# Product-key selection path: scores and indices paired together in PSUM, softmax normalisation moved to the gathered key/value copy

A Trainium2 kernel in raw Bass, reviewed for correctness before it was run.

## The reference

~~~python
import numpy as np
import jax
import jax.numpy as jnp
def _softmax(x, axis=-1):
    return jax.nn.softmax(x, axis=axis)
def _gelu(x):
    return jax.nn.gelu(x, approximate=True)
def _silu(x):
    return jax.nn.silu(x)
def _sigmoid(x):
    return jax.nn.sigmoid(x)
def _layernorm(x, axis=-1, eps=1e-05):
    m = jnp.mean(x, axis=axis, keepdims=True)
    v = jnp.var(x, axis=axis, keepdims=True)
    return (x - m) / jnp.sqrt(v + eps)
def _scatter_add(tgt, idx, src, axis=0):
    return tgt.at[idx].add(src)
def _segment_sum(src, seg, n):
    return jax.ops.segment_sum(src, seg, n)
kernel_name = 'mk_adj_ffn_d1_adj_r2_e08331'
def setup_inputs(seed: int=0):
    np.random.seed(seed)
    _w = jnp.asarray
    def _rec_inputs():
        import jax
        import jax.numpy as jnp
        _gk = jax.random.key(seed)
        x = -0.0002928 + 1 * jax.random.normal(jax.random.fold_in(_gk, 1), (16, 512, 128), jnp.float32)
        _a = jax.random.bernoulli(jax.random.fold_in(_gk, 2), 0.0078125, (16, 512, 512))
        _a = jnp.logical_or(_a, jnp.swapaxes(_a, -1, -2))
        _a = jnp.logical_or(_a, jnp.eye(512, dtype=bool))
        adj = _a.astype(jnp.int32)
        return (x, adj)
    x, adj = _rec_inputs()
    def _L0_gnn_setup():
        import jax, jax.numpy as jnp
        import numpy as np
        key = jax.random.key(seed)
        k1, k2, k3, k4 = jax.random.split(key, 4)
        B, N, F, U = (8, 1024, 128, 128)
        x = jax.random.normal(k1, (B, N, F), dtype=jnp.float32)
        adj = jax.random.randint(k2, (B, N, N), 0, 2, dtype=jnp.int32)
        W_msg = jax.random.normal(k3, (F, U), dtype=jnp.float32) / np.sqrt(F)
        W_upd = jax.random.normal(k4, (F, U), dtype=jnp.float32) / np.sqrt(F)
        bias = jnp.zeros((U,), dtype=jnp.float32)
        return {'x': x, 'adj': adj, 'W_msg': W_msg, 'W_upd': W_upd, 'bias': bias}
    _L0_gnn_all = _L0_gnn_setup()
    _L0_gnn_in = {k: v for k, v in _L0_gnn_all.items() if k in ('W_msg', 'W_upd', 'bias')}
    del _L0_gnn_all
    def _L0_ffn_setup():
        import jax, jax.numpy as jnp
        import numpy as np
        DIM = 128
        HEADS = 8
        NUM_KEYS = 128
        NUM_KV = NUM_KEYS ** 2
        PK_TOPK = 16
        FINAL_TOPK = 16
        DIM_KEY = DIM // 2
        P = 2
        def _pk(x, Wq_pk, pk_keys):
            b, n, _ = x.shape
            q = (x @ Wq_pk).reshape(b, n, P, HEADS, DIM_KEY).transpose(2, 0, 1, 3, 4)
            sim = jnp.einsum('pbnhd,pkhd->pbnhk', q, pk_keys)
            scores, idx = jax.lax.top_k(sim, PK_TOPK)
            idx0 = idx[0]
            idx1 = idx[1] * NUM_KEYS
            index = (idx0[..., :, None] + idx1[..., None, :]).reshape(b, n, HEADS, PK_TOPK * PK_TOPK)
            score = (scores[0][..., :, None] + scores[1][..., None, :]).reshape(b, n, HEADS, PK_TOPK * PK_TOPK)
            final_scores, pk_idx = jax.lax.top_k(score, FINAL_TOPK)
            final_indices = jnp.take_along_axis(index, pk_idx, axis=-1)
            final_scores = jax.nn.softmax(final_scores, axis=-1)
            return (final_scores, final_indices)
        key = jax.random.key(seed)
        ks = jax.random.split(key, 7)
        b, n = (2, 512)
        std = 0.02
        x = jax.random.normal(ks[0], (b, n, DIM), dtype=jnp.float32)
        Wq_pk = jax.random.normal(ks[1], (DIM, P * HEADS * DIM_KEY), dtype=jnp.float32) * std
        pk_keys = jax.random.normal(ks[2], (P, NUM_KEYS, HEADS, DIM_KEY), dtype=jnp.float32) * std
        Wq = jax.random.normal(ks[3], (DIM, HEADS * DIM), dtype=jnp.float32) * std
        keys_table = jax.random.normal(ks[4], (NUM_KV * HEADS, DIM), dtype=jnp.float32) * std
        values_table = jax.random.normal(ks[5], (NUM_KV * HEADS, DIM), dtype=jnp.float32) * std
        Wo = jax.random.normal(ks[6], (DIM * HEADS, DIM), dtype=jnp.float32) * std
        return {'x': x, 'Wq_pk': Wq_pk, 'pk_keys': pk_keys, 'Wq': Wq, 'keys_table': keys_table, 'values_table': values_table, 'Wo': Wo}
    _L0_ffn_all = _L0_ffn_setup()
    _L0_ffn_in = {k: v for k, v in _L0_ffn_all.items() if k in ('Wq_pk', 'pk_keys', 'Wq', 'keys_table', 'values_table', 'Wo')}
    del _L0_ffn_all
    return {'x': x, 'adj': adj, 'L0_gnn_W_msg': _L0_gnn_in['W_msg'], 'L0_gnn_W_upd': _L0_gnn_in['W_upd'], 'L0_gnn_bias': _L0_gnn_in['bias'], 'L0_ffn_Wq_pk': _L0_ffn_in['Wq_pk'], 'L0_ffn_pk_keys': _L0_ffn_in['pk_keys'], 'L0_ffn_Wq': _L0_ffn_in['Wq'], 'L0_ffn_keys_table': _L0_ffn_in['keys_table'], 'L0_ffn_values_table': _L0_ffn_in['values_table'], 'L0_ffn_Wo': _L0_ffn_in['Wo']}
def reference(x, adj, L0_gnn_W_msg, L0_gnn_W_upd, L0_gnn_bias, L0_ffn_Wq_pk, L0_ffn_pk_keys, L0_ffn_Wq, L0_ffn_keys_table, L0_ffn_values_table, L0_ffn_Wo):
    import jax
    import jax.numpy as jnp
    def _L0_gnn_ref(x, adj, W_msg, W_upd, bias):
        import jax, jax.numpy as jnp
        import numpy as np
        a = adj.astype(x.dtype)
        h = jnp.einsum('bnf,fu->bnu', x, W_msg)
        msg_sum = jnp.einsum('bij,biu->bju', a, h)
        deg = jnp.sum(a, axis=1)
        messages = jnp.where(deg[..., None] > 0, msg_sum / jnp.maximum(deg, 1.0)[..., None], 0.0)
        out = jnp.einsum('bnf,fu->bnu', x, W_upd) + messages + bias
        return jax.nn.relu(out)
    def _L0_ffn_ref(x, Wq_pk, pk_keys, Wq, keys_table, values_table, Wo):
        import jax, jax.numpy as jnp
        import numpy as np
        DIM = 128
        HEADS = 8
        NUM_KEYS = 128
        NUM_KV = NUM_KEYS ** 2
        PK_TOPK = 16
        FINAL_TOPK = 16
        DIM_KEY = DIM // 2
        P = 2
        def _pk(x, Wq_pk, pk_keys):
            b, n, _ = x.shape
            q = (x @ Wq_pk).reshape(b, n, P, HEADS, DIM_KEY).transpose(2, 0, 1, 3, 4)
            sim = jnp.einsum('pbnhd,pkhd->pbnhk', q, pk_keys)
            scores, idx = jax.lax.top_k(sim, PK_TOPK)
            idx0 = idx[0]
            idx1 = idx[1] * NUM_KEYS
            index = (idx0[..., :, None] + idx1[..., None, :]).reshape(b, n, HEADS, PK_TOPK * PK_TOPK)
            score = (scores[0][..., :, None] + scores[1][..., None, :]).reshape(b, n, HEADS, PK_TOPK * PK_TOPK)
            final_scores, pk_idx = jax.lax.top_k(score, FINAL_TOPK)
            final_indices = jnp.take_along_axis(index, pk_idx, axis=-1)
            final_scores = jax.nn.softmax(final_scores, axis=-1)
            return (final_scores, final_indices)
        b, n, d = x.shape
        q = (x @ Wq).reshape(b, n, HEADS, DIM) * DIM ** (-0.5)
        kv_scores, indices = _pk(x, Wq_pk, pk_keys)
        offsets = jnp.arange(HEADS, dtype=indices.dtype) * NUM_KV
        ind = indices + offsets[None, None, :, None]
        k = jnp.einsum('bnhk,bnhkd->bnhd', kv_scores, keys_table[ind])
        v = jnp.einsum('bnhk,bnhkd->bnhd', kv_scores, values_table[ind])
        sim = jnp.einsum('bihd,bjhd->bhij', q, k)
        neg = -jnp.finfo(sim.dtype).max
        causal = jnp.tril(jnp.ones((n, n), dtype=bool))
        sim = jnp.where(causal, sim, neg)
        attn = jax.nn.softmax(sim, axis=-1)
        out = jnp.einsum('bhij,bjhd->bhid', attn, v)
        out = out.transpose(0, 2, 1, 3).reshape(b, n, HEADS * DIM)
        return out @ Wo
    x = x + _L0_gnn_ref(_layernorm(x, axis=-1), adj, L0_gnn_W_msg, L0_gnn_W_upd, L0_gnn_bias)
    x = x + _L0_ffn_ref(_layernorm(x, axis=-1), L0_ffn_Wq_pk, L0_ffn_pk_keys, L0_ffn_Wq, L0_ffn_keys_table, L0_ffn_values_table, L0_ffn_Wo)
    return x
_drawn_inputs = setup_inputs
def setup_inputs(seed=0):
    import zlib
    import numpy as np
    out = dict(_drawn_inputs(seed))
    spreads = {'L0_gnn_bias': (0.0, 0.1)}
    factors = {'L0_ffn_Wq_pk': 8.0,
     'L0_ffn_pk_keys': 8.0,
     'L0_ffn_Wq': 64.0,
     'L0_ffn_keys_table': 64.0,
     'L0_ffn_values_table': 8.0,
     'L0_ffn_Wo': 8.0}
    for name, (base, spread) in spreads.items():
        noise = np.random.default_rng([zlib.crc32(name.encode()), seed]).standard_normal(out[name].shape)
        drawn = base * np.exp(spread * noise) if base else spread * noise
        out[name] = jnp.asarray(drawn.astype(out[name].dtype))
    for name, factor in factors.items():
        out[name] = (out[name] * factor).astype(out[name].dtype)
    return out
~~~

## The kernel before

This version passed the check below.

Parts that the change does not touch are left out, as marked.

~~~python
from concourse import bass, mybir
from concourse.alu_op_type import AluOpType as ALU
F32 = mybir.dt.float32
BF16 = mybir.dt.bfloat16
U32 = mybir.dt.uint32
I32 = mybir.dt.int32
ACT = mybir.ActivationFunctionType
AX = mybir.AxisListType
P = 128
B, N, D = 16, 512, 128
T = N // P
H = 8
SIDES, NKEYS, DKEY = 2, 128, 64
TOPK = 16
ROWS = NKEYS * NKEYS
GH = H - 1
DENSE = H - 1
SLOTS = GH * T
TOKENS = P // TOPK
GATHERS = P // TOKENS
BANDS = 4
PER_BAND = GATHERS // BANDS
BAND = P // BANDS
HALF_PASSES = NKEYS // 2
PASSES = 2 * HALF_PASSES
CHUNK = 4
KEYS = 2 * CHUNK
CHUNKS = PASSES // CHUNK
ONE = (1, 1, 1, 1, 1)
SIX = (2, 1, 1, 1, 1)
FEW = (1, 1, 0, 0, 0)
NONE = (0, 0, 0, 0, 0)
MIDDLE = [ONE] + [FEW] * 2 + [ONE] * 12 + [FEW] * 2 + [ONE] * 11
ENDING = [SIX] + [FEW] * 2 + [SIX] * 12 + [FEW] * 2 + [SIX] * 2 + [ONE] * 6 + [NONE] * 3
OWN = {15: 0, 16: 1}
LEFT = {1: 2, 2: 3}
OWN_LAST = {15: 0, 16: 1, 25: 2, 26: 3}
PREP = {1: 0, 0: 20}
RUN = [TOPK // (i + 1) for i in range(TOPK)]
START = [sum(RUN[:i]) for i in range(TOPK)]
NCAND = sum(RUN)
GROUPS = []
for _i in range(TOPK):
    if GROUPS and RUN[GROUPS[-1][0]] == RUN[_i]:
        GROUPS[-1][1] += 1
    else:
        GROUPS.append([_i, 1])
PAIRS = [(0, 2), (2, 2)]
FIRST_TILES = [(0, 1), (1, 1), (2, 2)]
LOWEST = -3.4e38
EPS = 1e-5
SCALE = float(D) ** -0.5
def buf(h):
    return 2 if h == GH - 1 else h % 2
def got_no(n):
    return n % 3 if n < SLOTS - 1 else 1
def got_back(n):
    return next(d for d in range(1, 6) if got_no((n - d) % SLOTS) == got_no(n))
def attend_no(b, n, left, first, last):
    dense = set(OWN_LAST if last else OWN) | (set() if first else set(LEFT))
    place = n + len([m for m in dense if m < n]) + left
    return place if first else b * (SLOTS + T) + (place - 2)
def program(nc, x, adj, w_msg, w_upd, bias, wqpk_t, keys_t, wq, table, dense, wo, out):
    def sb(name, shape, dt=F32):
        return nc.alloc_sbuf_tensor(name, shape, dt)
    def pb(name):
        return nc.alloc_psum_tensor(name, [P, 512], F32)
    sem = nc.alloc_semaphore
    tab = [sb(f"tab{i}", [P, KEYS, 2 * D]) for i in range(2)]
    wqpk_sb = tab[0][0:DKEY, :, :].rearrange("p a d -> p (a d)")
    keys_sb = tab[1][0:DKEY, :, :].rearrange("p a d -> p (a d)")
    w_hu = sb("w_hu", [P, 2 * D])
    bias_all = sb("bias_all", [P, D])
    w_sim = sb("w_sim", [P, H * SIDES * NKEYS])
    wq_sb = sb("wq_sb", [P, H * D])
    wo_sb = sb("wo_sb", [P, H, D])
    ident = sb("ident", [P, P])
    ident_b = sb("ident_b", [P, P], BF16)
    mask = sb("mask", [P, N])
    group_of = sb("group_of", [P, GATHERS])
    token_of = sb("token_of", [P, TOKENS])
    band_mask = sb("band_mask", [P, PER_BAND, BAND])
    iota_i = sb("iota_i", [P, NKEYS], I32)
    iota_f = sb("iota_f", [P, NKEYS])
    x_in = sb("x_in", [P, T, D])
    adj_i = sb("adj_i", [P, T, N], I32)
    adj_f = sb("adj_f", [P, T, N])
    stats = sb("stats", [P, T, 6])
    meanvar = sb("meanvar", [P, T, 2])
    var = sb("var", [P, T])
    sd = sb("sd", [P, T])
    rstd = sb("rstd", [P, T])
    rstd2 = sb("rstd2", [P, T])
    xn = sb("xn", [P, T, D])
    xnT = xn[:, :, :].rearrange("p t d -> p (t d)")
    hu = sb("hu", [P, T, 2 * D + 1])
    deg = sb("deg", [P, T])
    degpos = sb("degpos", [P, T])
    x2 = sb("x2", [P, T, D])
    upd = x2
    x2nT = sb("x2nT", [P, N])
    sim = sb("sim", [P, T, SIDES * NKEYS])
    sim_rest = sb("sim_rest", [P, 2 * SIDES, NKEYS])
    top_v = sb("top_v", [P, T, SIDES, TOPK])
    top_i = sb("top_i", [P, T, SIDES, TOPK], U32)
    top_f = sb("top_f", [P, T, SIDES, TOPK])
    cand = sb("cand", [P, T, NCAND])
    cand_rest = sb("cand_rest", [P, T, NCAND])
    best = sb("best", [P, T, TOPK])
    place = sb("place", [P, T, TOPK], U32)
    onehot = sb("onehot", [P, 2, TOPK, NCAND])
    gap = sb("gap", [P, T, TOPK])
    wexp = sb("wexp", [P, T, TOPK])
    wsum = sb("wsum", [P, T])
    rows = sb("rows", [P, T * GATHERS], U32)
    spread = sb("spread", [P, T, GATHERS, BAND])
    chosen = sb("chosen", [P, 2, 2, TOPK])
    lifted = sb("lifted", [P, 2, 2, TOKENS, TOPK])
    qT = [sb(f"qT{i}", [P, N]) for i in range(3)]
    got = [sb(f"got{i}", [P, GATHERS, 2 * D]) for i in range(3)]
    kv = sb("kv", [P, T, 2 * D])
    keyT = sb("keyT", [P, N])
    neg = sb("neg", [P, N])
    neg_max = sb("neg_max", [P, 1])
    prob = sb("prob", [P, N])
    prob_sum = sb("prob_sum", [P, 1])
# ... lines 127 to 130 left out
    fin = sb("fin", [P, T, D])
    sim_d = sb("sim_d", [P, T, SIDES * NKEYS])
    top_v_d = sb("top_v_d", [P, 2, SIDES, TOPK])
    top_i_d = sb("top_i_d", [P, 2, SIDES, TOPK], U32)
    top_f_d = sb("top_f_d", [P, 2, SIDES, TOPK])
    cand_d = sb("cand_d", [P, 2, NCAND])
    rest_d = sb("rest_d", [P, 2, NCAND])
    left_d = sb("left_d", [P, 2, NCAND])
    taken_d = sb("taken_d", [P, 2, NCAND])
    best_d = sb("best_d", [P, 2, TOPK])
    gap_d = sb("gap_d", [P, 2, TOPK])
    wexp_d = sb("wexp_d", [P, 2, TOPK])
    z_inv = sb("z_inv", [P, T])
    put = sb("put", [P, 2, SIDES, TOPK])
    hits = sb("hits", [P, TOPK, NKEYS], BF16)
    count_sb = sb("count_sb", [P, 2, NKEYS])
    rank1 = sb("rank1", [P, T, NKEYS])
    shift1 = sb("shift1", [P, T, NKEYS])
    expo = [sb(f"expo{i}", [P, 4, NKEYS]) for i in range(2)]
    wide = [sb(f"wide{i}", [P, 4, NKEYS]) for i in range(2)]
    wideT = [sb(f"wideT{i}", [P, 4 * P]) for i in range(2)]
    kv_d = sb("kv_d", [P, T, 2 * D])
    keyT_d = sb("keyT_d", [P, N])
    qT_d = sb("qT_d", [P, N])
    front_ps = [pb("front_ps0"), pb("front_ps1")]
    comb_ps = pb("comb_ps")
    score_ps = pb("score_ps")
    probT_ps = pb("probT_ps")
    const_ps = pb("const_ps")
    dense_ps = pb("dense_ps")
    wideT_ps = pb("wideT_ps")
    keyT_ps = probT_ps[:, 0:P]
    proj_ps = probT_ps[:, 0:D]
    headT_ps = score_ps[:, 0:P]
    moved_ps = score_ps[:, 256:256 + 4 * GATHERS].rearrange("p (q g) -> p q g", q=4)
    sum_ps = comb_ps[:, 256:512].rearrange("p (i k) -> p i k", i=2)
    in_token_ps = const_ps[:, 0:TOKENS]
    iota_ps = const_ps[:, 16:16 + NCAND]
    cand_row = const_ps[:, 128:128 + 2 * NCAND].rearrange("p (t c) -> p t c", t=2)
    count_ps = const_ps[:, 256:512].rearrange("p (t k) -> p t k", t=2)
    fold_ps = [score_ps, probT_ps]
    gnn_loaded, keys_loaded, heads_loaded = sem("gnn_loaded"), sem("keys_loaded"), sem("heads_loaded")
    x_loaded, adj_loaded, out_stored = sem("x_loaded"), sem("adj_loaded"), sem("out_stored")
    tab_loaded = [sem(f"tab_loaded{i}") for i in range(2)]
    zeroed, consts = sem("zeroed"), sem("consts")
    fold_ready, fold_copied, ones_ready = sem("fold_ready"), sem("fold_copied"), sem("ones_ready")
    x_used, adj_cast = sem("x_used"), sem("adj_cast")
    var_ready, sd_ready = sem("var_ready"), sem("sd_ready")
    xn_ready, xnT_ready, xnT_copied = sem("xn_ready"), sem("xnT_ready"), sem("xnT_copied")
    hu_ready, hu_copied, msg_ready = sem("hu_ready"), sem("hu_copied"), sem("msg_ready")
    q_ready, q_copied = sem("q_ready"), sem("q_copied")
    sim_ready, sim_copied, sim_used = sem("sim_ready"), sem("sim_copied"), sem("sim_used")
    gap_ready, wexp_ready, rows_ready = sem("gap_ready"), sem("wexp_ready"), sem("rows_ready")
    lifted_ready, moved_ready, spread_ready = sem("lifted_ready"), sem("moved_ready"), sem("spread_ready")
    gathered = [sem(f"gathered{t}") for t in range(T)]
    gathered_end = [sem(f"gathered_end{i}") for i in range(PER_BAND)]
    combined, kv_copied = sem("combined"), sem("kv_copied")
    keyT_ready, keyT_copied = sem("keyT_ready"), sem("keyT_copied")
    scored, neg_ready, prob_ready = sem("scored"), sem("neg_ready"), sem("prob_ready")
    probT_ready, probT_copied = sem("probT_ready"), sem("probT_copied")
    headT_ready, headT_copied = sem("headT_ready"), sem("headT_copied")
    projected, added = sem("projected"), sem("added")
    fin_ready, fin_free = sem("fin_ready"), sem("fin_free")
    sim_d_ready, sim_d_copied = sem("sim_d_ready"), sem("sim_d_copied")
    q_d_ready, q_d_copied = sem("q_d_ready"), sem("q_d_copied")
    gap_d_ready, wexp_d_ready, z_ready, shift_ready = (
# ... lines 197 to 203 left out
    def past(n):
        return max(n, 0) if isinstance(n, int) else n
    def schedule(eng, first, batch):
        first()
# ... lines 208 to 214 left out
    def _(sp):
# ... lines 216 to 229 left out
        def first():
# ... lines 231 to 239 left out
            sp.sem_inc(fin_free, 1)
            sp.wait_ge(fold_copied, SIDES * H // 4)
        def batch(b, first=False, last=False):
            if not last:
# ... lines 244 to 255 left out
    def _(pool):
        pool.memset(ident[:, :], 0.0).then_inc(zeroed, 1)
        pool.memset(mask[:, :], 0.0).then_inc(zeroed, 1)
        pool.iota(iota_i[:, :], pattern=[[1, NKEYS]], base=0, channel_multiplier=0).then_inc(consts, 1)
        pool.wait_ge(zeroed, 2)
        pool.affine_select(out=ident[:, :], in_=ident[:, :], compare_op=ALU.not_equal, fill=1.0, base=0,
# ... lines 262 to 266 left out
        def batch(b, first=False, last=False):
            for n in range(SLOTS):
# ... lines 269 to 275 left out
                for c in range(PER_BAND):
                    for g in range(c, GATHERS, PER_BAND):
                        pool.indirect_dma_start(
                            out=got[got_no(n)][:, g, :], out_offset=None, in_=table,
                            in_offset=bass.IndirectOffsetOnAxis(
                                ap=rows[:, t * GATHERS + g:t * GATHERS + g + 1], axis=0),
                        ).then_inc(gathered_end[c] if last and n == SLOTS - 1 else gathered[t], 16)
        schedule(pool, first, batch)
    @block.tensor
    def _(pe):
        def fold():
            pe.wait_ge(keys_loaded, 2 * 16)
            for g in range(SIDES * H // 4):
# ... lines 289 to 294 left out
                last.then_inc(fold_ready, 1)
            pe.wait_ge(fold_copied, SIDES * H // 4)
        def transpose_xn(m):
            pe.wait_ge(xn_ready, m + 1)
# ... lines 299 to 348 left out
        def query_dense(b):
            pe.wait_ge(q_copied, b * GH + 2)
            pe.matmul(front_ps[0][:, :], wq_sb[:, DENSE * D:(DENSE + 1) * D], x2nT[:, :], start=True,
                      stop=True).then_inc(q_d_ready, 1)
# ... lines 353 to 374 left out
        def multiply(b, k):
# ... lines 376 to 390 left out
            mm.then_inc(dense_done, 1)
        def passes(b, k0, count, first):
            for k in range(k0, k0 + count):
                if k >= 2:
# ... lines 395 to 399 left out
        def key_transpose(a, t, src, copied, done):
            pe.wait_ge(copied, done)
            pe.wait_ge(added, a)
            pe.transpose(keyT_ps, src[:, t, 0:D], ident[:, :]).then_inc(keyT_ready, 1)
        def scores(a, t, queries, keys):
            pe.wait_ge(keyT_copied, a + 1)
# ... lines 406 to 447 left out
        def batch(b, first=False, last=False):
            plan = ENDING if last else MIDDLE
            k = 0
            for n in range(SLOTS):
# ... lines 452 to 454 left out
                if t == 0:
# ... lines 456 to 461 left out
                    if h == GH - 2 and not last:
                        pe.wait_ge(q_copied, b * GH + GH)
                        transpose_xn(b * 2 + 3)
                        front_dense(b + 1, 0, b * GH + (GH - 1))
# ... lines 466 to 471 left out
                if not end:
                    pe.wait_ge(gathered[t], s * (GATHERS * 16) + GATHERS * 16)
                pe.wait_ge(spread_ready, s * T + (T if t >= 2 else 2))
                pe.wait_ge(kv_copied, slot)
                sums = 4 + min(4, max(0, n - PREP[1] - 3)) + (0 if last else min(4, max(0, n - PREP[0] - 3)))
                pe.wait_ge(sum_taken, b * 8 + sums)
# ... lines 478 to 487 left out
                if n == 11 and not last:
                    pe.wait_ge(q_copied, b * GH + 4)
                    transpose_xn(b * 2 + 2)
                if n == 13 and not last:
                    pe.wait_ge(q_copied, b * GH + 5)
                    gnn_hu(b + 1)
                if n == 14 and not last:
# ... lines 495 to 534 left out
    def _(act):
        def copy(dst, src, scale=1.0):
            return act.activation(dst, src, ACT.Copy, scale=scale)
        def fold():
            for g in range(SIDES * H // 4):
                act.wait_ge(fold_ready, g + 1)
                copy(w_sim[:, g * 512:(g + 1) * 512], fold_ps[g % 2][:, :]).then_inc(fold_copied, 1)
        def root(m):
            act.wait_ge(var_ready, m + 1)
            act.activation(sd[:, :], var[:, :], ACT.Sqrt).then_inc(sd_ready, 1)
        def gnn_xnT(b):
            act.wait_ge(xnT_ready, b * 2 + 1)
            copy(xnT, front_ps[0][:, :]).then_inc(xnT_copied, 1)
        def gnn_adj(b):
            act.wait_ge(adj_loaded, b * 16 + 16)
            copy(adj_f[:, :, :], adj_i[:, :, :]).then_inc(adj_cast, 1)
        def gnn_hu(b):
            for i in range(2):
                act.wait_ge(hu_ready, b * 2 + i + 1)
                ps = front_ps[1 - i][:, :].rearrange("p (t c) -> p t c", t=2)
                copy(hu[:, 2 * i:2 * i + 2, 0:D], ps[:, :, 0:D])
                copy(hu[:, 2 * i:2 * i + 2, D + 1:], ps[:, :, D:2 * D]).then_inc(hu_copied, 1)
        def gnn_out(b):
            act.wait_ge(xnT_ready, b * 2 + 2)
            copy(x2nT[:, :], front_ps[0][:, :]).then_inc(xnT_copied, 1)
        def front(b, h):
            f = b * GH + h
            for i in range(2):
                act.wait_ge(sim_ready, f * 2 + i + 1)
                act.wait_ge(sim_used, past(f * T + (2 * i - 2)))
                copy(sim[:, 2 * i:2 * i + 2, :], front_ps[i][:, :]).then_inc(sim_copied, 1)
            act.wait_ge(q_ready, f + 1)
            copy(qT[buf(h)][:, :], front_ps[0][:, :], scale=SCALE).then_inc(q_copied, 1)
        def front_dense(b, half):
            act.wait_ge(sim_d_ready, b * 2 + (half + 1))
            copy(sim_d[:, 2 * half:2 * half + 2, :], front_ps[1][:, :]).then_inc(sim_d_copied, 1)
        def query_dense(b):
            act.wait_ge(q_d_ready, b + 1)
            copy(qT_d[:, :], front_ps[0][:, :], scale=SCALE).then_inc(q_d_copied, 1)
        def weights(m, t, nt):
            act.wait_ge(gap_ready, m + (t + nt))
            act.activation(wexp[:, t:t + nt, :], gap[:, t:t + nt, :], ACT.Exp).then_inc(wexp_ready, nt)
        def weights_dense(b, half):
            act.wait_ge(gap_d_ready, b * 2 + (half + 1))
            act.activation(wexp_d[:, :, :], gap_d[:, :, :], ACT.Exp).then_inc(wexp_d_ready, 1)
        def raise_(b, k):
            m = b * PASSES + k
            half = k // HALF_PASSES
            if k % HALF_PASSES == 0:
                act.wait_ge(shift_ready, b * 2 + (half + 1))
            act.wait_ge(wide_ready, past(m - 1))
            for u in range(2):
                for v in range(2):
                    key = (2 * k + u) % NKEYS
                    last = act.activation(expo[k % 2][:, 2 * u + v, :], sim_d[:, 2 * half + v, 0:NKEYS], ACT.Exp,
                                          bias=shift1[:, 2 * half + v, key:key + 1])
            last.then_inc(expo_ready, 1)
        def take_wideT(b, k):
            m = b * PASSES + k
            act.wait_ge(wideT_ready, m + 1)
            act.wait_ge(dense_done, past(m - 1))
            copy(wideT[k % 2][:, :], wideT_ps[:, :]).then_inc(wideT_copied, 1)
        def take_dense(b, half):
            act.wait_ge(dense_done, b * PASSES + (half + 1) * HALF_PASSES)
            act.wait_ge(z_ready, b * 2 + (half + 1))
            for v in range(2):
                t = 2 * half + v
                copy(kv_d[:, t, :], dense_ps[:, v * 2 * D:(v + 1) * 2 * D],
                     scale=z_inv[:, t:t + 1]).then_inc(kv_d_copied, 1)
        def passes(b, k0, count, first, last):
            for k in range(k0, k0 + count):
                if k == HALF_PASSES + 2:
# ... lines 607 to 618 left out
        def take_keyT(a, t, keys):
            act.wait_ge(keyT_ready, a + 1)
            copy(keys[:, t * P:(t + 1) * P], keyT_ps).then_inc(keyT_copied, 1)
        def exponent(a, t):
            act.wait_ge(neg_ready, a + 1)
            act.activation(prob[:, 0:(t + 1) * P], neg[:, 0:(t + 1) * P], ACT.Exp, bias=neg_max[:, :],
                           scale=-1.0, accum_out=prob_sum[:, :]).then_inc(prob_ready, 1)
        def take_probT(a, t):
            act.wait_ge(probT_ready, a + 1)
            copy(probT[:, 0:(t + 1) * P], probT_ps[:, 0:(t + 1) * P]).then_inc(probT_copied, 1)
        def take_headT(a):
            act.wait_ge(headT_ready, a + 1)
            copy(headT[:, :], headT_ps).then_inc(headT_copied, 1)
        def first():
            root(0)
# ... lines 634 to 647 left out
        def batch(b, first=False, last=False):
            plan = ENDING if last else MIDDLE
            k = 0
            for n in range(SLOTS):
# ... lines 652 to 654 left out
                if t == 0:
                    if h < GH - 1:
                        front(b, h + 1)
                    elif not last:
                        front(b + 1, 0)
                    if h == 0:
                        front_dense(b, 1)
                    if h == GH - 2 and not last:
                        gnn_out(b + 1)
                        front_dense(b + 1, 0)
                if n == 3:
                    query_dense(b)
                if last and n == SLOTS - 3:
                    take_wideT(b, PASSES - 1)
                    take_dense(b, 1)
                half, of_d, o = None, b, n - PREP[1]
                if o <= 6:
                    half = 1
                elif n >= PREP[0] and not last:
                    half, of_d, o = 0, b + 1, n - PREP[0]
                a = attend_no(b, n, 0, first, last)
                k = passes(b, k, w[0], first, last)
                act.wait_ge(combined, slot + 1)
                copy(kv[:, t, :], comb_ps[:, 0:2 * D]).then_inc(kv_copied, 1)
                k = passes(b, k, w[1], first, last)
                take_keyT(a, t, keyT)
                if n == 9 and not last:
                    root(b * 2 + 2)
                if n == 11 and not last:
                    gnn_xnT(b + 1)
                if n == 12 and not last:
                    gnn_adj(b + 1)
                if n == 13 and not last:
                    gnn_hu(b + 1)
                if n == 17 and not last:
                    root(b * 2 + 3)
                k = passes(b, k, w[2], first, last)
                if t in (1, 3) and not (last and h == GH - 1):
                    weights((s + 1) * T, *PAIRS[t // 2])
                if half is not None and o == 2:
                    weights_dense(of_d, half)
                exponent(a, t)
# ... lines 697 to 699 left out
                take_headT(a)
                tile = None
                if n in (OWN_LAST if last else OWN):
                    tile = (OWN_LAST if last else OWN)[n]
# ... lines 704 to 713 left out
    def _(dve):
        count = [0]
        def link(instruction):
            instruction.then_inc(chain, 1)
            count[0] += 1
            return count[0]
        def after(n):
            dve.wait_ge(chain, n)
        def restart():
            after(count[0])
            dve.sem_clear(chain)
            count[0] = 0
        def setup():
            dve.wait_ge(consts, 3)
            link(dve.tensor_reduce(token_of[:, :], ident[:, :].rearrange("p (e r) -> p e r", r=TOPK), AX.X, ALU.add))
            link(dve.tensor_reduce(group_of[:, :], ident[:, :].rearrange("p (g e) -> p g e", e=TOKENS), AX.X, ALU.add))
            link(dve.tensor_reduce(in_token_ps, ident[:, :].rearrange("p (g e) -> p e g", e=TOKENS), AX.X, ALU.add))
            link(dve.tensor_copy(ident_b[:, :], ident[:, :]))
            link(dve.tensor_copy(iota_f[:, :], iota_i[:, :]))
            c = link(dve.memset(band_mask[:, :, :], 0.0))
            after(c)
            for i in range(PER_BAND):
                link(dve.tensor_copy(band_mask[:, i, i * TOKENS:(i + 1) * TOKENS], token_of[:, :]))
            for u in range(2):
                link(dve.tensor_scalar(put[:, u, 1, :], iota_f[:, 0:TOPK], -1.0, float(TOPK), ALU.mult, ALU.add))
            link(dve.tensor_copy(iota_ps, iota_i[:, 0:NCAND]))
            after(link(dve.memset(hu[:, :, D:D + 1], 1.0)))
            dve.sem_inc(ones_ready, 1)
            restart()
        def norm_stats(src):
# ... lines 744 to 748 left out
            after(c)
            dve.tensor_scalar(var[:, :], meanvar[:, :, 1], EPS, None, ALU.add).then_inc(var_ready, 1)
        def norm_scale(src, m):
            dve.wait_ge(sd_ready, m + 1)
# ... lines 753 to 767 left out
        def gnn_msg(b, first_batch=False):
# ... lines 769 to 786 left out
            if first_batch:
                link(dve.tensor_copy(acc[:, :, :], x2[:, :, :]))
                norm_stats(x2)
        def top_sixteen(phase, lanes):
            for src, left, v, ix in lanes:
                if phase:
                    after(count[0] - len(lanes) + 1)
                if phase == 0:
                    link(dve.max(v[:, 0:8], src))
                if phase == 1:
                    link(dve.max_index(ix[:, 0:8], v[:, 0:8], src))
                if phase == 2:
                    link(dve.match_replace(left, v[:, 0:8], src, LOWEST))
                if phase == 3:
                    link(dve.max(v[:, 8:16], left))
                if phase == 4:
                    link(dve.max_index(ix[:, 8:16], v[:, 8:16], left))
        def rank(f, t0, nt, phase):
            if phase == 0:
                dve.wait_ge(sim_copied, f * 2 + (t0 // 2 + 1))
                dve.sem_inc(held, 1)
            top_sixteen(phase, [(sim[:, t0 + u, p * NKEYS:(p + 1) * NKEYS], sim_rest[:, 2 * u + p, :],
                                 top_v[:, t0 + u, p, :], top_i[:, t0 + u, p, :])
                                for u in range(nt) for p in range(SIDES)])
            if phase == 4:
                after(count[0])
                dve.sem_inc(sim_used, nt)
        def rank_dense(b, half, phase):
            if phase == 0:
                dve.wait_ge(sim_d_copied, b * 2 + (half + 1))
                dve.sem_inc(held, 1)
            top_sixteen(phase, [(sim_d[:, 2 * half + u, p * NKEYS:(p + 1) * NKEYS], sim_rest[:, 2 * u + p, :],
                                 top_v_d[:, u, p, :], top_i_d[:, u, p, :])
                                for u in range(2) for p in range(SIDES)])
            if phase == 4:
                after(count[0])
        def pair_up(dst, side0, side1, nt):
            for g, n in GROUPS:
                w = RUN[g]
                o = dst[:, :, START[g]:START[g] + n * w].rearrange("p t (a w) -> p t a w", a=n)
                link(dve.tensor_tensor(o, side0[:, :, g:g + n].unsqueeze(3).broadcast_to([P, nt, n, w]),
                                       side1[:, :, 0:w].unsqueeze(2).broadcast_to([P, nt, n, w]), ALU.add))
        def pairs_of(t0, nt):
            these = slice(t0, t0 + nt)
            link(dve.tensor_copy(top_f[:, these, 0, :], top_i[:, these, 0, :]))
            c = link(dve.tensor_scalar(top_f[:, these, 1, :], top_i[:, these, 1, :], float(NKEYS), None, ALU.mult))
            pair_up(cand[:, these, :], top_v[:, these, 0, :], top_v[:, these, 1, :], nt)
            after(c)
            pair_up(cand_row[:, 0:nt, :], top_f[:, these, 0, :], top_f[:, these, 1, :], nt)
            after(count[0])
        def best_of(t0, nt):
            these = slice(t0, t0 + nt)
            for phase in range(5):
                top_sixteen(phase, [(cand[:, t, :], cand_rest[:, t, :], best[:, t, :], place[:, t, :])
                                    for t in range(t0, t0 + nt)])
            dve.tensor_tensor(gap[:, these, :], best[:, these, :], best[:, these, 0:1].broadcast_to([P, nt, TOPK]),
                              ALU.subtract).then_inc(gap_ready, nt)
            after(count[0])
        def one_hot(t0, nt):
            m = nt * TOPK
            after(link(dve.tensor_tensor(
                onehot[:, 0:nt, :, :].rearrange("p t k c -> p (t k) c"),
                place[:, t0:t0 + nt, :].rearrange("p t k -> p (t k)").unsqueeze(2).broadcast_to([P, m, NCAND]),
                iota_ps.unsqueeze(1).broadcast_to([P, m, NCAND]), ALU.is_equal)))
        def hot_rows(nt):
            hot = onehot[:, 0:nt, :, :]
            after(link(dve.tensor_tensor(hot, hot,
                                         cand_row[:, 0:nt, :].unsqueeze(2).broadcast_to([P, nt, TOPK, NCAND]),
                                         ALU.mult)))
        def sum_rows(nt):
            link(dve.tensor_reduce(chosen[:, 0:nt, 0, :], onehot[:, 0:nt, :, :], AX.X, ALU.add))
        def lift(m, t0, nt):
            these = slice(t0, t0 + nt)
            dve.wait_ge(wexp_ready, m + (t0 + nt))
            dve.sem_inc(held, 1)
            after(link(dve.tensor_reduce(wsum[:, these], wexp[:, these, :], AX.X, ALU.add)))
            after(link(dve.reciprocal(wsum[:, these], wsum[:, these])))
            after(link(dve.tensor_tensor(chosen[:, 0:nt, 1, :], wexp[:, these, :],
                                         wsum[:, these].unsqueeze(2).broadcast_to([P, nt, TOPK]), ALU.mult)))
            dve.tensor_tensor(lifted[:, 0:nt, :, :, :].rearrange("p u q e r -> p (u q) e r"),
                              in_token_ps.unsqueeze(1).unsqueeze(3).broadcast_to([P, 2 * nt, TOKENS, TOPK]),
                              chosen[:, 0:nt, :, :].rearrange("p u q r -> p (u q) r").unsqueeze(2).broadcast_to(
                                  [P, 2 * nt, TOKENS, TOPK]), ALU.mult).then_inc(lifted_ready, nt)
        def take_moved(m, t0, nt, h):
            dve.wait_ge(moved_ready, m + (t0 + nt))
            dve.sem_inc(held, 1)
            dve.tensor_scalar(rows[:, t0 * GATHERS:(t0 + nt) * GATHERS].rearrange("p (u g) -> p u g", u=nt),
                              moved_ps[:, 0:nt, :], float(h * ROWS), None, ALU.add).then_inc(rows_ready, nt)
            dve.tensor_tensor(
                spread[:, t0:t0 + nt, :, :].rearrange("p t (j c) m -> p (t j) c m", j=BANDS),
                band_mask[:, :, :].unsqueeze(1).broadcast_to([P, nt * BANDS, PER_BAND, BAND]),
                moved_ps[:, 2:2 + nt, :].rearrange("p u (j c) -> p (u j) c", j=BANDS).unsqueeze(3).broadcast_to(
                    [P, nt * BANDS, PER_BAND, BAND]), ALU.mult).then_inc(spread_ready, nt)
        def pairs_dense(b):
            link(dve.tensor_copy(top_f_d[:, :, :, :], top_i_d[:, :, :, :]))
            pair_up(cand_d, top_v_d[:, :, 0, :], top_v_d[:, :, 1, :], 2)
            after(count[0])
        def best_dense(half, part):
            for u in range(2):
# ... lines 886 to 889 left out
                if part == 1:
                    after(link(dve.max(v[:, 8:16], rest_d[:, u, :])))
                    link(dve.match_replace(left_d[:, u, :], v[:, 8:16], rest_d[:, u, :], LOWEST))
            after(count[0])
            if part == 1:
                dve.tensor_tensor(gap_d[:, :, :], best_d[:, :, :], best_d[:, :, 0:1].broadcast_to([P, 2, TOPK]),
# ... lines 896 to 959 left out
        def negate(a, t):
# ... lines 961 to 963 left out
            dve.tensor_tensor_reduce(out=neg[:, 0:n], in0=score_ps[:, 0:n], in1=mask[:, N - n:N], scale=-1.0,
                                     scalar=-LOWEST, op0=ALU.add, op1=ALU.min,
                                     accum_out=neg_max[:, :]).then_inc(neg_ready, 1)
        def add(a, t, b, finish, renew):
            dve.wait_ge(prob_ready, a + 1)
            dve.sem_inc(held, 1)
# ... lines 970 to 973 left out
            after(c)
            c = link(dve.scalar_tensor_tensor((fin if finish else acc)[:, t, :], proj_ps, prob_inv[:, :],
                                              acc[:, t, :], ALU.mult, ALU.add))
            after(c)
            if finish:
# ... lines 979 to 982 left out
        def first():
            setup()
            gnn_in(0)
            norm_scale(x_in, 0)
            gnn_msg(0, first_batch=True)
            norm_scale(x2, 1)
            for t, nt in FIRST_TILES:
                for phase in range(5):
                    rank(0, t, nt, phase)
                pairs_of(t, nt)
                best_of(t, nt)
                one_hot(t, nt)
                hot_rows(nt)
                sum_rows(nt)
                lift(0, t, nt)
                take_moved(0, t, nt, 0)
            for phase in range(5):
                rank_dense(0, 0, phase)
            pairs_dense(0)
            best_dense(0, 0)
            best_dense(0, 1)
            count_dense()
            norm_dense(0, 0)
            for g in range(4):
                for part in range(4):
                    hit(0, 0, g, part)
                take_sum(0, 0, g)
            weigh(0, 0)
            restart()
        def batch(b, first=False, last=False):
            plan = ENDING if last else MIDDLE
            k = 0
            for n in range(SLOTS):
                h, t = n // T, n % T
                s = b * GH + h
                w = plan[n]
                more = not (last and h == GH - 1)
                m = (s + 1) * T
                t0, nt = PAIRS[t // 2]
# ... lines 1022 to 1062 left out
                if more and t % 2 == 1:
                    one_hot(t0, nt)
                if half is not None and o == 0:
                    rank_dense(of_d, half, 0)
                if half is not None and o == 1:
                    pairs_dense(of_d)
                if half is not None and o == 2:
                    count_dense()
                if half is not None and o == 3:
                    norm_dense(of_d, half)
                if n == 10 and not last:
                    norm_scale(x_in, b * 2 + 2)
                if n == 18 and not last:
                    norm_scale(x2, b * 2 + 3)
                k = passes(b, k, w[3], last)
                hit_part(3)
                if more and t % 2 == 0:
                    rank(s + 1, t0, nt, 4)
                if more and t % 2 == 1:
                    hot_rows(nt)
                if half is not None and o == 0:
                    rank_dense(of_d, half, 1)
                k = passes(b, k, w[4], last)
                if more and t % 2 == 1:
                    sum_rows(nt)
                    lift(m, t0, nt)
                if half is not None and o == 0:
                    rank_dense(of_d, half, 2)
                if half is not None and 3 <= o <= 6:
                    take_sum(of_d, half, o - 3)
                final = h == GH - 1 and (last or t < 2)
                add(a, t, b, final, final and not last)
                tile, of = None, b
                if n in (OWN_LAST if last else OWN):
                    tile = (OWN_LAST if last else OWN)[n]
                elif n in LEFT and not first:
                    tile, of = LEFT[n], b - 1
                if tile is not None:
                    a = attend_no(b, n, 1, first, last)
                    negate(a, tile)
                    left = n in LEFT
                    add(a, tile, of, left, left)
                if t in (1, 3) and more:
                    dve.wait_ge(combined, s * T + (t + 1))
                    take_moved(m, t0, nt, h + 1 if h < GH - 1 else 0)
                if t == T - 1:
                    restart()
        schedule(dve, first, batch)
    block_ctx.__exit__(None, None, None)
def kernel(x, adj, L0_gnn_W_msg, L0_gnn_W_upd, L0_gnn_bias, L0_ffn_Wq_pk, L0_ffn_pk_keys, L0_ffn_Wq,
           L0_ffn_keys_table, L0_ffn_values_table, L0_ffn_Wo):
# ... lines 1114 to 1130 left out
    args = [nc.dram_tensor(f"in_{n}", a.shape, mybir.dt.from_np(a.dtype), kind="ExternalInput").ap()
            for n, a in arrays.items()]
    out = nc.dram_tensor("out", (B, N, D), F32, kind="ExternalOutput").ap()
# ... lines 1134 to 1137 left out
~~~

## The change

The change shortens the Vector engine's work per pair of tiles. Scores and row numbers sit side by side in one tensor `top`, so a single `pair_up` forms both candidate tables, now held in the PSUM view `cand`. ScalarE writes the exponentials straight into `chosen`, and the unnormalised weights go through the lift and the gather-combine. The reciprocal of each token's sum, kept in a triple-buffered `wsum`, is applied as the per-partition scale when ScalarE copies the combined key/value out of PSUM.

~~~diff
--- before.py
+++ after.py
@@ -51,8 +51,10 @@
 EPS = 1e-5
 SCALE = float(D) ** -0.5
 def buf(h):
     return 2 if h == GH - 1 else h % 2
+def sum_no(h):
+    return 2 if h == GH - 1 else h % 2
 def got_no(n):
     return n % 3 if n < SLOTS - 1 else 1
 def got_back(n):
     return next(d for d in range(1, 6) if got_no((n - d) % SLOTS) == got_no(n))
@@ -78,8 +80,9 @@
     ident_b = sb("ident_b", [P, P], BF16)
     mask = sb("mask", [P, N])
     group_of = sb("group_of", [P, GATHERS])
     token_of = sb("token_of", [P, TOKENS])
+    in_token = sb("in_token", [P, TOKENS])
     band_mask = sb("band_mask", [P, PER_BAND, BAND])
     iota_i = sb("iota_i", [P, NKEYS], I32)
     iota_f = sb("iota_f", [P, NKEYS])
     x_in = sb("x_in", [P, T, D])
@@ -100,19 +103,16 @@
     upd = x2
     x2nT = sb("x2nT", [P, N])
     sim = sb("sim", [P, T, SIDES * NKEYS])
     sim_rest = sb("sim_rest", [P, 2 * SIDES, NKEYS])
-    top_v = sb("top_v", [P, T, SIDES, TOPK])
+    top = sb("top", [P, SIDES, T, 2, TOPK])
     top_i = sb("top_i", [P, T, SIDES, TOPK], U32)
-    top_f = sb("top_f", [P, T, SIDES, TOPK])
-    cand = sb("cand", [P, T, NCAND])
     cand_rest = sb("cand_rest", [P, T, NCAND])
     best = sb("best", [P, T, TOPK])
     place = sb("place", [P, T, TOPK], U32)
     onehot = sb("onehot", [P, 2, TOPK, NCAND])
     gap = sb("gap", [P, T, TOPK])
-    wexp = sb("wexp", [P, T, TOPK])
-    wsum = sb("wsum", [P, T])
+    wsum = sb("wsum", [P, 3, T])
     rows = sb("rows", [P, T * GATHERS], U32)
     spread = sb("spread", [P, T, GATHERS, BAND])
     chosen = sb("chosen", [P, 2, 2, TOPK])
     lifted = sb("lifted", [P, 2, 2, TOKENS, TOPK])
@@ -163,11 +163,10 @@
     proj_ps = probT_ps[:, 0:D]
     headT_ps = score_ps[:, 0:P]
     moved_ps = score_ps[:, 256:256 + 4 * GATHERS].rearrange("p (q g) -> p q g", q=4)
     sum_ps = comb_ps[:, 256:512].rearrange("p (i k) -> p i k", i=2)
-    in_token_ps = const_ps[:, 0:TOKENS]
-    iota_ps = const_ps[:, 16:16 + NCAND]
-    cand_row = const_ps[:, 128:128 + 2 * NCAND].rearrange("p (t c) -> p t c", t=2)
+    iota_ps = const_ps[:, 0:NCAND]
+    cand = const_ps[:, 56:56 + 4 * NCAND].rearrange("p (t k c) -> p t k c", t=2, k=2)
     count_ps = const_ps[:, 256:512].rearrange("p (t k) -> p t k", t=2)
     fold_ps = [score_ps, probT_ps]
     gnn_loaded, keys_loaded, heads_loaded = sem("gnn_loaded"), sem("keys_loaded"), sem("heads_loaded")
     x_loaded, adj_loaded, out_stored = sem("x_loaded"), sem("adj_loaded"), sem("out_stored")
@@ -180,8 +179,9 @@
     hu_ready, hu_copied, msg_ready = sem("hu_ready"), sem("hu_copied"), sem("msg_ready")
     q_ready, q_copied = sem("q_ready"), sem("q_copied")
     sim_ready, sim_copied, sim_used = sem("sim_ready"), sem("sim_copied"), sem("sim_used")
     gap_ready, wexp_ready, rows_ready = sem("gap_ready"), sem("wexp_ready"), sem("rows_ready")
+    wsum_ready = sem("wsum_ready")
     lifted_ready, moved_ready, spread_ready = sem("lifted_ready"), sem("moved_ready"), sem("spread_ready")
     gathered = [sem(f"gathered{t}") for t in range(T)]
     gathered_end = [sem(f"gathered_end{i}") for i in range(PER_BAND)]
     combined, kv_copied = sem("combined"), sem("kv_copied")
@@ -572,9 +572,9 @@
             act.wait_ge(q_d_ready, b + 1)
             copy(qT_d[:, :], front_ps[0][:, :], scale=SCALE).then_inc(q_d_copied, 1)
         def weights(m, t, nt):
             act.wait_ge(gap_ready, m + (t + nt))
-            act.activation(wexp[:, t:t + nt, :], gap[:, t:t + nt, :], ACT.Exp).then_inc(wexp_ready, nt)
+            act.activation(chosen[:, 0:nt, 1, :], gap[:, t:t + nt, :], ACT.Exp).then_inc(wexp_ready, nt)
         def weights_dense(b, half):
             act.wait_ge(gap_d_ready, b * 2 + (half + 1))
             act.activation(wexp_d[:, :, :], gap_d[:, :, :], ACT.Exp).then_inc(wexp_d_ready, 1)
         def raise_(b, k):
@@ -674,9 +674,10 @@
                     half, of_d, o = 0, b + 1, n - PREP[0]
                 a = attend_no(b, n, 0, first, last)
                 k = passes(b, k, w[0], first, last)
                 act.wait_ge(combined, slot + 1)
-                copy(kv[:, t, :], comb_ps[:, 0:2 * D]).then_inc(kv_copied, 1)
+                act.wait_ge(wsum_ready, s * T + (T if t >= 2 else 2))
+                copy(kv[:, t, :], comb_ps[:, 0:2 * D], scale=wsum[:, sum_no(h), t:t + 1]).then_inc(kv_copied, 1)
                 k = passes(b, k, w[1], first, last)
                 take_keyT(a, t, keyT)
                 if n == 9 and not last:
                     root(b * 2 + 2)
@@ -726,9 +727,9 @@
         def setup():
             dve.wait_ge(consts, 3)
             link(dve.tensor_reduce(token_of[:, :], ident[:, :].rearrange("p (e r) -> p e r", r=TOPK), AX.X, ALU.add))
             link(dve.tensor_reduce(group_of[:, :], ident[:, :].rearrange("p (g e) -> p g e", e=TOKENS), AX.X, ALU.add))
-            link(dve.tensor_reduce(in_token_ps, ident[:, :].rearrange("p (g e) -> p e g", e=TOKENS), AX.X, ALU.add))
+            link(dve.tensor_reduce(in_token[:, :], ident[:, :].rearrange("p (g e) -> p e g", e=TOKENS), AX.X, ALU.add))
             link(dve.tensor_copy(ident_b[:, :], ident[:, :]))
             link(dve.tensor_copy(iota_f[:, :], iota_i[:, :]))
             c = link(dve.memset(band_mask[:, :, :], 0.0))
             after(c)
@@ -805,9 +806,9 @@
             if phase == 0:
                 dve.wait_ge(sim_copied, f * 2 + (t0 // 2 + 1))
                 dve.sem_inc(held, 1)
             top_sixteen(phase, [(sim[:, t0 + u, p * NKEYS:(p + 1) * NKEYS], sim_rest[:, 2 * u + p, :],
-                                 top_v[:, t0 + u, p, :], top_i[:, t0 + u, p, :])
+                                 top[:, p, t0 + u, 0, :], top_i[:, t0 + u, p, :])
                                 for u in range(nt) for p in range(SIDES)])
             if phase == 4:
                 after(count[0])
                 dve.sem_inc(sim_used, nt)
@@ -827,18 +828,18 @@
                 link(dve.tensor_tensor(o, side0[:, :, g:g + n].unsqueeze(3).broadcast_to([P, nt, n, w]),
                                        side1[:, :, 0:w].unsqueeze(2).broadcast_to([P, nt, n, w]), ALU.add))
         def pairs_of(t0, nt):
             these = slice(t0, t0 + nt)
-            link(dve.tensor_copy(top_f[:, these, 0, :], top_i[:, these, 0, :]))
-            c = link(dve.tensor_scalar(top_f[:, these, 1, :], top_i[:, these, 1, :], float(NKEYS), None, ALU.mult))
-            pair_up(cand[:, these, :], top_v[:, these, 0, :], top_v[:, these, 1, :], nt)
-            after(c)
-            pair_up(cand_row[:, 0:nt, :], top_f[:, these, 0, :], top_f[:, these, 1, :], nt)
+            link(dve.tensor_copy(top[:, 0, these, 1, :], top_i[:, these, 0, :]))
+            after(link(dve.tensor_scalar(top[:, 1, these, 1, :], top_i[:, these, 1, :], float(NKEYS), None, ALU.mult)))
+            pair_up(cand[:, 0:nt, :, :].rearrange("p t k c -> p (t k) c"),
+                    top[:, 0, these, :, :].rearrange("p t k a -> p (t k) a"),
+                    top[:, 1, these, :, :].rearrange("p t k a -> p (t k) a"), 2 * nt)
             after(count[0])
         def best_of(t0, nt):
             these = slice(t0, t0 + nt)
             for phase in range(5):
-                top_sixteen(phase, [(cand[:, t, :], cand_rest[:, t, :], best[:, t, :], place[:, t, :])
+                top_sixteen(phase, [(cand[:, t - t0, 0, :], cand_rest[:, t, :], best[:, t, :], place[:, t, :])
                                     for t in range(t0, t0 + nt)])
             dve.tensor_tensor(gap[:, these, :], best[:, these, :], best[:, these, 0:1].broadcast_to([P, nt, TOPK]),
                               ALU.subtract).then_inc(gap_ready, nt)
             after(count[0])
@@ -850,24 +851,23 @@
                 iota_ps.unsqueeze(1).broadcast_to([P, m, NCAND]), ALU.is_equal)))
         def hot_rows(nt):
             hot = onehot[:, 0:nt, :, :]
             after(link(dve.tensor_tensor(hot, hot,
-                                         cand_row[:, 0:nt, :].unsqueeze(2).broadcast_to([P, nt, TOPK, NCAND]),
+                                         cand[:, 0:nt, 1, :].unsqueeze(2).broadcast_to([P, nt, TOPK, NCAND]),
                                          ALU.mult)))
         def sum_rows(nt):
             link(dve.tensor_reduce(chosen[:, 0:nt, 0, :], onehot[:, 0:nt, :, :], AX.X, ALU.add))
-        def lift(m, t0, nt):
+        def lift(m, t0, nt, h):
             these = slice(t0, t0 + nt)
             dve.wait_ge(wexp_ready, m + (t0 + nt))
             dve.sem_inc(held, 1)
-            after(link(dve.tensor_reduce(wsum[:, these], wexp[:, these, :], AX.X, ALU.add)))
-            after(link(dve.reciprocal(wsum[:, these], wsum[:, these])))
-            after(link(dve.tensor_tensor(chosen[:, 0:nt, 1, :], wexp[:, these, :],
-                                         wsum[:, these].unsqueeze(2).broadcast_to([P, nt, TOPK]), ALU.mult)))
+            after(count[0])
             dve.tensor_tensor(lifted[:, 0:nt, :, :, :].rearrange("p u q e r -> p (u q) e r"),
-                              in_token_ps.unsqueeze(1).unsqueeze(3).broadcast_to([P, 2 * nt, TOKENS, TOPK]),
+                              in_token[:, :].unsqueeze(1).unsqueeze(3).broadcast_to([P, 2 * nt, TOKENS, TOPK]),
                               chosen[:, 0:nt, :, :].rearrange("p u q r -> p (u q) r").unsqueeze(2).broadcast_to(
                                   [P, 2 * nt, TOKENS, TOPK]), ALU.mult).then_inc(lifted_ready, nt)
+            after(link(dve.tensor_reduce(wsum[:, sum_no(h), these], chosen[:, 0:nt, 1, :], AX.X, ALU.add)))
+            dve.reciprocal(wsum[:, sum_no(h), these], wsum[:, sum_no(h), these]).then_inc(wsum_ready, nt)
         def take_moved(m, t0, nt, h):
             dve.wait_ge(moved_ready, m + (t0 + nt))
             dve.sem_inc(held, 1)
             dve.tensor_scalar(rows[:, t0 * GATHERS:(t0 + nt) * GATHERS].rearrange("p (u g) -> p u g", u=nt),
@@ -993,9 +993,9 @@
                 best_of(t, nt)
                 one_hot(t, nt)
                 hot_rows(nt)
                 sum_rows(nt)
-                lift(0, t, nt)
+                lift(0, t, nt, 0)
                 take_moved(0, t, nt, 0)
             for phase in range(5):
                 rank_dense(0, 0, phase)
             pairs_dense(0)
@@ -1084,9 +1084,9 @@
                     rank_dense(of_d, half, 1)
                 k = passes(b, k, w[4], last)
                 if more and t % 2 == 1:
                     sum_rows(nt)
-                    lift(m, t0, nt)
+                    lift(m, t0, nt, h + 1 if h < GH - 1 else 0)
                 if half is not None and o == 0:
                     rank_dense(of_d, half, 2)
                 if half is not None and 3 <= o <= 6:
                     take_sum(of_d, half, o - 3)
~~~

## The check

The check is the build for the chip, then a run in the instruction-level simulator with its race detector on. The run must end, and the outputs must be finite and agree with the reference within bounds. The ways it can end:

A. it passes
B. a data race: two accesses to the same memory (SBUF, PSUM or DRAM) that nothing orders, a PSUM bank conflict among them
C. a semaphore race: a wait that different increments can meet, or an increment or clear that is not ordered with a wait and can change what the wait sees
D. deadlock or hang: instructions wait on each other for ever, whether the build finds the cycle, the simulator stops, or the run times out
E. NaN or inf turns up in an output or on the way
F. wrong values: finite, but they differ from the reference by more than the check allows
G. a read of memory that was never written or still holds another tile's data, or an access out of bounds
H. the build refuses the kernel: no space, an operand or instruction that the hardware rules do not allow, or a check of the builder such as low-precision accumulation
I. the chip stops the program with an error

## The review, before the run

**PSUM layout.** `NCAND` = 16+8+5+4+3+2+2+2+8 = 50. `iota_ps` takes columns 0–49. `cand` takes 56 to 56+4·50 = 256, and `count_ps` starts at 256, so nothing overlaps. In the visible code only VectorE touches `const_ps`. The tensor_tensor writes have SBUF inputs. `max`, `max_index`, `match_replace` and `hot_rows` each take one PSUM tensor, as the PSUM page allows. All writes are fp32.

**Shapes.** In `top` the t step is 32 = 2·16, and in `cand` it is 100 = 2·50. Both `(t k)` merges are therefore regular, also for `nt` = 1. The groups of `pair_up` cover all 50 columns, so nothing unwritten is read. Slot k=0 holds score sums; k=1 holds idx0 + 128·idx1, as before.

**Lifetime of `cand`.** It shrank from four tiles to two lanes. Its last score reader is `best_of`, and its last row reader is `hot_rows`. The old `cand_row` already lived from `pairs_of` to `hot_rows` in two lanes. `pairs_of` waits for the index conversions before pairing and ends in `after(count[0])`.

**`chosen`, now written by two engines.** This is the place that deserves the least trust.
- ScalarE writes `chosen[:, 0:nt, 1, :]` after `gap_ready`. VectorE writes `chosen[:, 0:nt, 0, :]` in `sum_rows`, possibly at the same time. The elements are disjoint: 16–31 and 48–63 against 0–15 and 32–47.
- Read after write: `lift` waits on `wexp_ready`, then on `after(count[0])` for `sum_rows`.
- Write after read: the previous pair's `tensor_reduce` is followed by `after(link(...))`. The `lifted` product is unlinked, but `take_moved` waits on `moved_ready`, which PE raises after consuming `lifted`. Both come before the next `best_of` raises `gap_ready`, including the 1,1,2 tiles in `first`.

**`wsum` read after write.** The reciprocal raises `wsum_ready` by `nt`. `first` contributes 1+1+2 = 4, and each later head adds 2 at t=1 and 2 at t=3 of the head before it. ScalarE waits for `s * T + (T if t >= 2 else 2)`. For s=0 that is 2, 2, 4, 4; for s=1 it is 6, 6, 8, 8. Each is met by lifts already issued in the previous head. PE's wait on `spread_ready` uses the same count, and `take_moved` follows `lift`, so no new cycle appears.

**`wsum` write after read.** `sum_no` gives 0,1,0,1,0,1,2.
- During head h, VectorE writes the buffer of h+1, which differs from that of h. At the batch boundary head 6 reads buffer 2 while head 0's sums go to buffer 0.
- Reuse comes two or more heads later. Before `lift` in slot (h,1), VectorE has passed `add` of slot (h,0), which waits on `prob_ready`. ScalarE raises that after the key/value copies of head h−1. The chain kv copy, transpose, score, exponent orders it.
- The in-place reciprocal is preceded by `after(link(tensor_reduce))`. It is not linked, so `restart()` still clears a settled `chain`.

**Numerics.** `comb_ps` partitions are tokens: gather g = 4j+c holds token 32j+8c+e, and `band_mask` places it there. A `[P,1]` scale per token is therefore the right normaliser. Each sum is at least 1 because the largest exponent is 0, so the reciprocal is finite. Scaling after the sum changes only rounding.

**Builder.** A ScalarE Copy with a pointer scale already exists in `take_dense`. SBUF use falls: `top_v`, `top_f`, `cand` and `wexp` go, while `top`, a small `in_token` and a larger `wsum` arrive. One semaphore is added. No removed name appears in the visible remainder; the omitted lines are described as untouched.

Remaining doubt: a detector that judged `chosen` by bounding range, an unseen user of `const_ps`, or a builder limit on `max` reading PSUM.

Chances: A 0.88, B 0.04, C 0.01, D 0.01, E 0.005, F 0.02, G 0.01, H 0.02, I 0.005.

Forecast: A

## The result

The version passed the check. It also gave the right result on a Trainium2 chip.

## Why

The simulator run ended with the race detector on and values within bounds, and the chip also gave the right result. No variant with a piece removed is shown, so each slip below is argued from the code and was not run.

**Normaliser moved past a linear step.** The old `lift` multiplied `wexp` by the reciprocal sum before the weights were spread. Now the raw exponentials are spread, and the combined rows are scaled in `copy(kv[:, t, :], comb_ps[:, 0:2 * D], scale=wsum[:, sum_no(h), t:t + 1])`. The combine is linear in the weights, so the result is the same apart from rounding. The scale covers all `2 * D` columns, so keys and values both receive it. The row numbers in `chosen[:, 0:nt, 0, :]` are not scaled. The factor has to belong to the token on each partition of `comb_ps`, and `band_mask` puts each token on its own partition. Scaling only `0:D` would have left the values unnormalised.

**`wsum_ready`.** Each `lift` adds `nt`: 1+1+2 = 4 in `first`, then 2 and 2 for each following head. ScalarE waits for `s * T + (T if t >= 2 else 2)`, which is 2, 2, 4, 4 for s=0 and 6, 6, 8, 8 for s=1. In VectorE's code the `lift` for head h+1 stands in head h, ahead of the slots that wait for it, so no cycle forms. A wait of `s * T + T` would also have been met, because both lifts of a head stand in the head before it. A wait of 2 less would not by itself have covered the tile being copied.

**`wsum` reuse.** `sum_no` gives 0, 1, 0, 1, 0, 1, 2. While head h is read, the sums written belong to head h+1 and go to another buffer. At the batch end, head 6 reads buffer 2 while head 0's sums go to buffer 0. A buffer returns two or more heads later. By then `add` of slot (h, 0) has waited on `prob_ready`, which ScalarE raises after its copies for head h−1. A plain `h % 2` would have put head 6 and the next batch's head 0 in the same buffer. By the code shown the order would still hold there: `lift` waits on `wexp_ready`, which ScalarE's `weights` raises in the same slot after `take_keyT`, and so after the copies of the tiles whose sums `lift` overwrites.

**`chosen` with two writers.** ScalarE writes index 1 and VectorE writes index 0, on disjoint elements. `lift` waits on `wexp_ready` and then `after(count[0])`, so it sees both halves. ScalarE's next write waits for `gap_ready` from the next `best_of`. That call needs `pairs_of`, which reads `top_i`, and `rank(s + 1, t0, nt, 4)` completes `top_i` in the following even slot. `take_moved` of the previous pair stands at the end of the odd slot before, and waits on `moved_ready`, which depends on `lifted`. `after(link(dve.tensor_reduce(...)))` settles the other read.

**`cand` in two lanes of PSUM.** Columns 56 to 255 hold 4·50 values, and `count_ps` starts at 256. A start of 57 would have put the last column into `count_ps`. The lanes are free again after `hot_rows` in the odd slot, while the next `pairs_of` needs `rank` phase 4 from the even slot after it. Row numbers up to 16383 are exact in fp32.

**Merged `pair_up`.** `top` steps 32 over t and 16 over k, and `cand` steps 100 and 50, so both `(t k)` merges are single steps.

**Not settled.** The runs do not show whether the two writers of `chosen` overlapped in time, or whether the `wsum_ready` wait is strictly needed given the order through `spread_ready` and `combined`.

## On a chip

"PSUM — Partial Sum Buffer" says two engines in one bank and quadrant at once raise an error and can spoil data. In the visible code only VectorE touches `const_ps`, and the chip run shown was right, though its timing is not shown.

## The review in hindsight

The forecast was right. What decided it was closing each moved buffer by a concrete order: the count 2, 2, 4, 4 then 6, 6, 8, 8 for `wsum_ready`, the `sum_no` sequence with its batch wrap, and 56 + 4·50 = 256 against `count_ps`.

One step was shorter than it should be. The review said of the two reads of `chosen` that "Both come before the next `best_of` raises `gap_ready`", without placing `best_of`, whose call in `batch` is in left-out lines. The visible code does fix it: `best_of` needs `pairs_of`, which needs `top_i` from `rank(s + 1, t0, nt, 4)` in the even slot, and `take_moved` stands at the end of the odd slot before. The same argument covers the two lanes of `cand`, which the review supported by naming the last readers and by comparison with the old `cand_row`.

The few points left for B rested in part on how the detector treats disjoint strided writes to `chosen`; the run raised no report there.

## What to carry to other kernels

When a normaliser is moved past a linear step, check that every column receives it, that nothing else passing through the step is scaled, and that the partition carrying the factor is the same token. When a value produced one head ahead is read later by another engine, list the buffer number for every head including the batch wrap, and count the semaphore for the first two heads. When two tensors are packed into one, check that the merged strides are regular and that the last column stops short of the neighbouring view.
